# Expert phase: token blocks transposed on the Vector engine in 32×32 squares, with row loads moved to the Activation queue

A Trainium2 kernel in raw Bass, reviewed for correctness before it was run.

## The reference

~~~python
import numpy as np
import jax
import jax.numpy as jnp
def _softmax(x, axis=-1):
    return jax.nn.softmax(x, axis=axis)
def _gelu(x):
    return jax.nn.gelu(x, approximate=True)
def _silu(x):
    return jax.nn.silu(x)
def _sigmoid(x):
    return jax.nn.sigmoid(x)
def _layernorm(x, axis=-1, eps=1e-05):
    m = jnp.mean(x, axis=axis, keepdims=True)
    v = jnp.var(x, axis=axis, keepdims=True)
    return (x - m) / jnp.sqrt(v + eps)
def _scatter_add(tgt, idx, src, axis=0):
    return tgt.at[idx].add(src)
def _segment_sum(src, seg, n):
    return jax.ops.segment_sum(src, seg, n)
kernel_name = 'mk_xattn_ffn_d1_seqx_r4_cb5258'
def setup_inputs(seed: int=0):
    np.random.seed(seed)
    _w = jnp.asarray
    def _rec_inputs():
        import jax
        import jax.numpy as jnp
        _rk = jax.random.key(seed)
        x = 7.22e-05 + 1 * jax.random.normal(jax.random.fold_in(_rk, 1), (64, 128, 256), jnp.float32)
        _lenS = 128 - jax.random.randint(jax.random.fold_in(_rk, 7), (64,), 0, max(1, 128 // 4) + 1, jnp.int32)
        _lenS2 = 128 - jax.random.randint(jax.random.fold_in(_rk, 8), (64,), 0, max(1, 128 // 4) + 1, jnp.int32)
        _ctx_1024P = jax.random.normal(jax.random.fold_in(_rk, 11), (64, 16, 256), jnp.float32)
        _ctx_1024c = jax.random.dirichlet(jax.random.fold_in(_rk, 511), 0.3 * jnp.ones((16,), jnp.float32), (64, 128))
        _ctx_1024t = jnp.einsum('bsk,bkd->bsd', _ctx_1024c, _ctx_1024P)
        _ctx_1024t = _ctx_1024t * jax.lax.rsqrt(jnp.mean(jnp.square(_ctx_1024t)) + 1e-12) * 0.953939
        ctx_1024 = 4.13588e-05 + 0.999923 * (_ctx_1024t + 0.3 * jax.random.normal(jax.random.fold_in(_rk, 611), (64, 128, 256), jnp.float32))
        return (x, ctx_1024)
    x, ctx_1024 = _rec_inputs()
    def _L0_xattn_setup():
        import jax, jax.numpy as jnp
        import numpy as np
        import math
        B, S, D, H = (4, 512, 256, 16)
        DH = D // H
        def _split_heads(x):
            b, s, _ = x.shape
            return x.reshape(b, s, H, DH).transpose(0, 2, 1, 3)
        key = jax.random.key(seed)
        ks = jax.random.split(key, 12)
        sc = 1.0 / math.sqrt(D)
        return {'x_q': jax.random.normal(ks[0], (B, S, D), jnp.float32), 'x_kv': jax.random.normal(ks[1], (B, S, D), jnp.float32), 'W_q': jax.random.normal(ks[2], (D, D), jnp.float32) * sc, 'b_q': jnp.zeros((D,), jnp.float32), 'W_k': jax.random.normal(ks[3], (D, D), jnp.float32) * sc, 'b_k': jnp.zeros((D,), jnp.float32), 'W_v': jax.random.normal(ks[4], (D, D), jnp.float32) * sc, 'b_v': jnp.zeros((D,), jnp.float32), 'W_out': jax.random.normal(ks[5], (D, D), jnp.float32) * sc, 'b_out': jnp.zeros((D,), jnp.float32)}
    _L0_xattn_all = _L0_xattn_setup()
    _L0_xattn_in = {k: v for k, v in _L0_xattn_all.items() if k in ('W_q', 'b_q', 'W_k', 'b_k', 'W_v', 'b_v', 'W_out', 'b_out')}
    del _L0_xattn_all
    def _L0_ffn_setup():
        import jax, jax.numpy as jnp
        import numpy as np
        D = 256
        H = 512
        E = 8
        K = 2
        B, T = (4, 512)
        key = jax.random.key(seed)
        ks = jax.random.split(key, 7)
        s = 0.02
        return {'x': jax.random.normal(ks[0], (B, T, D), dtype=jnp.float32), 'W1': jax.random.normal(ks[1], (E, D, 2 * H), dtype=jnp.float32) * s, 'b1': jnp.zeros((E, 2 * H), dtype=jnp.float32), 'W2': jax.random.normal(ks[2], (E, H, D), dtype=jnp.float32) * s, 'b2': jnp.zeros((E, D), dtype=jnp.float32), 'Wr': jax.random.normal(ks[3], (D, E), dtype=jnp.float32) * s, 'br': jnp.zeros((E,), dtype=jnp.float32)}
    _L0_ffn_all = _L0_ffn_setup()
    _L0_ffn_in = {k: v for k, v in _L0_ffn_all.items() if k in ('W1', 'b1', 'W2', 'b2', 'Wr', 'br')}
    del _L0_ffn_all
    return {'x': x, 'ctx_1024': ctx_1024, 'L0_xattn_W_q': _L0_xattn_in['W_q'], 'L0_xattn_b_q': _L0_xattn_in['b_q'], 'L0_xattn_W_k': _L0_xattn_in['W_k'], 'L0_xattn_b_k': _L0_xattn_in['b_k'], 'L0_xattn_W_v': _L0_xattn_in['W_v'], 'L0_xattn_b_v': _L0_xattn_in['b_v'], 'L0_xattn_W_out': _L0_xattn_in['W_out'], 'L0_xattn_b_out': _L0_xattn_in['b_out'], 'L0_ffn_W1': _L0_ffn_in['W1'], 'L0_ffn_b1': _L0_ffn_in['b1'], 'L0_ffn_W2': _L0_ffn_in['W2'], 'L0_ffn_b2': _L0_ffn_in['b2'], 'L0_ffn_Wr': _L0_ffn_in['Wr'], 'L0_ffn_br': _L0_ffn_in['br']}
def reference(x, ctx_1024, L0_xattn_W_q, L0_xattn_b_q, L0_xattn_W_k, L0_xattn_b_k, L0_xattn_W_v, L0_xattn_b_v, L0_xattn_W_out, L0_xattn_b_out, L0_ffn_W1, L0_ffn_b1, L0_ffn_W2, L0_ffn_b2, L0_ffn_Wr, L0_ffn_br):
    import jax
    import jax.numpy as jnp
    def _L0_xattn_ref(x_q, x_kv, W_q, b_q, W_k, b_k, W_v, b_v, W_out, b_out):
        import jax, jax.numpy as jnp
        import numpy as np
        import math
        B, S, D, H = (4, 512, 256, 16)
        DH = D // H
        def _split_heads(x):
            b, s, _ = x.shape
            return x.reshape(b, s, H, DH).transpose(0, 2, 1, 3)
        q = x_q @ W_q.T + b_q
        k = x_kv @ W_k.T + b_k
        v = x_kv @ W_v.T + b_v
        qh, kh, vh = (_split_heads(q), _split_heads(k), _split_heads(v))
        scale = 1.0 / math.sqrt(DH)
        scores = jnp.einsum('bhqd,bhkd->bhqk', qh, kh) * scale
        attn = jax.nn.softmax(scores, axis=-1)
        ctx = jnp.einsum('bhqk,bhkd->bhqd', attn, vh)
        ctx = ctx.transpose(0, 2, 1, 3).reshape(x_q.shape[0], x_q.shape[1], D)
        return ctx @ W_out.T + b_out
    def _L0_ffn_ref(x, W1, b1, W2, b2, Wr, br):
        import jax, jax.numpy as jnp
        import numpy as np
        D = 256
        H = 512
        E = 8
        K = 2
        B, T = (4, 512)
        Bb, Tt, Dd = x.shape
        xf = x.reshape(-1, Dd)
        logits = xf @ Wr + br
        topk_val, topk_idx = jax.lax.top_k(logits, K)
        scores = jax.nn.softmax(topk_val, axis=-1)
        h = jnp.einsum('nd,edh->enh', xf, W1) + b1[:, None, :]
        a, g = jnp.split(h, 2, axis=-1)
        act = jax.nn.silu(a) * g
        out_e = jnp.einsum('enh,ehd->end', act, W2) + b2[:, None, :]
        out_ne = out_e.transpose(1, 0, 2)
        gathered = jnp.take_along_axis(out_ne, topk_idx[:, :, None], axis=1)
        out = jnp.sum(gathered * scores[:, :, None], axis=1)
        return out.reshape(Bb, Tt, Dd)
    x = x + _L0_xattn_ref(_layernorm(x, axis=-1), ctx_1024, L0_xattn_W_q, L0_xattn_b_q, L0_xattn_W_k, L0_xattn_b_k, L0_xattn_W_v, L0_xattn_b_v, L0_xattn_W_out, L0_xattn_b_out)
    x = x + _L0_ffn_ref(_layernorm(x, axis=-1), L0_ffn_W1, L0_ffn_b1, L0_ffn_W2, L0_ffn_b2, L0_ffn_Wr, L0_ffn_br)
    return x
_drawn_inputs = setup_inputs
def setup_inputs(seed=0):
    import zlib
    import numpy as np
    out = dict(_drawn_inputs(seed))
    spreads = {'L0_xattn_b_q': (0.0, 0.385),
     'L0_xattn_b_k': (0.0, 0.8),
     'L0_xattn_b_v': (0.0, 0.1),
     'L0_xattn_b_out': (0.0, 0.1),
     'L0_ffn_b1': (0.0, 0.8),
     'L0_ffn_b2': (0.0, 0.1),
     'L0_ffn_br': (0.0, 0.1)}
    factors = {'L0_ffn_W1': 3.476, 'L0_ffn_W2': 3.451}
    for name, (base, spread) in spreads.items():
        noise = np.random.default_rng([zlib.crc32(name.encode()), seed]).standard_normal(out[name].shape)
        drawn = base * np.exp(spread * noise) if base else spread * noise
        out[name] = jnp.asarray(drawn.astype(out[name].dtype))
    for name, factor in factors.items():
        out[name] = (out[name] * factor).astype(out[name].dtype)
    return out
~~~

## The kernel before

This version passed the check below.

Parts that the change does not touch are left out, as marked.

~~~python
from contextlib import ExitStack
import concourse.bass as bass
from concourse import mybir
F32 = mybir.dt.float32
F32R = mybir.dt.float32r
BF16 = mybir.dt.bfloat16
I32 = mybir.dt.int32
U32 = mybir.dt.uint32
ALU = mybir.AluOpType
ACT = mybir.ActivationFunctionType
AX_X = mybir.AxisListType.X
P = 128
D = 256
KC = D // P
H = 16
DH = D // H
E = 8
TOPK = 2
F = 512
FC = F // P
EPS = 1e-5
SCALE = DH ** -0.5
GB = 4
LB = 8
HC = 4
NCH = H // HC
ROW = 272
TOK, GATE = D, D + 1
EB = 2 * P
ET = EB // P
C_ID, C_TRI, C_ONE, C_I8, C_BASE, C_THR, C_BLK, C_T8, C_P, C_PAR, C_END = 0, 128, 256, 384, 392, 400, 464, 608, 672, 673, 675
C_BQ, C_BK, C_BV, C_WR, C_ALL = 675, 677, 679, 681, 700
DT = 32
LG, RK = D, D + 32
def sizes(NB):
    T = NB * P
    REG = T + EB
    NBLK = (T * TOPK + E * (EB - 1)) // EB
    return T, REG, NBLK
def moe_layer(nc, x, ctxT, wqT, wkT, wvT, woT, bo, w1, b1, w2, b2, br, cst, out):
    NB = x.shape[0]
    T, REG, NBLK = sizes(NB)
    NI = NB // LB
    assert NB % LB == 0 and NI >= 3
    xs = nc.dram_tensor("routed_rows", (E * REG + EB, ROW), F32, kind="Internal").ap()
    outer = ExitStack()
    with outer:
        def sem(name):
            return outer.enter_context(nc.semaphore(name))
        bank = [outer.enter_context(nc.psum_tensor(f"bank{i}", [P, 512], F32)) for i in range(8)]
        consts = outer.enter_context(nc.sbuf_tensor("consts", [P, C_ALL], F32))
        cm = outer.enter_context(nc.sbuf_tensor("routed_before", [P, GB + 1, E], BF16))
        ones_bf = outer.enter_context(nc.sbuf_tensor("ones_bf", [P, P], BF16))
# ... lines 54 to 59 left out
def attention(nc, sem, bank, consts, ident, ones_bf, cm, s_const, s_carry, NB, NI, REG, xs,
# ... lines 61 to 69 left out
    with ExitStack() as ctx:
        def sb(name, shape, dt):
            return ctx.enter_context(nc.sbuf_tensor(name, shape, dt))
# ... lines 73 to 166 left out
        def _(sp):
# ... lines 168 to 175 left out
            def before():
# ... lines 177 to 185 left out
                for dst, b in ((bob, bo), (brb, br)):
                    sp.dma_start(dst[:], b.rearrange("(o n) -> o n", o=1).to_broadcast([P, b.shape[0]])).then_inc(s_w, 16)
                for t in range(LB, LB + 6):
                    load_x(t)
# ... lines 190 to 211 left out
        def _(pe):
            mm = nc.tensor.matmul
            def split3(dst, a_hi, a_lo, b_hi, b_lo):
                n = len(a_hi)
                for c in range(n):
# ... lines 217 to 219 left out
                return last
            def to_T(t, bk):
                pe.wait_ge(s_xn, count(t))
                for c in range(KC):
                    last = nc.tensor.transpose(bk[:, c * P:(c + 1) * P], xn[:, t % LB, c * P:(c + 1) * P], ident)
                last.then_inc(s_xT, 1)
            def qk_proj(g, o, bk):
                par = g % 2
                if o == 0:
                    pe.wait_ge(s_xl, GB * (g + 1))
                if o == 2:
                    pe.wait_ge(s_clo, KC * (g + 1))
                w, c0, src = (0 if o < 2 else 1), (o % 2) * P, (0 if o < 2 else KC)
                split3(bk[:, :],
                       [w_hi[:, w, c, c0:c0 + P] for c in range(KC)], [w_lo[:, w, c, c0:c0 + P] for c in range(KC)],
                       [t_hi[:, par, src + c, :] for c in range(KC)], [t_lo[:, par, src + c, :] for c in range(KC)]
                       ).then_inc(s_qk, 1)
            def v_proj(t, bk):
                q, par = t % GB, (t // GB) % 2
                pe.wait_ge(s_clo, KC * (t // GB + 1))
# ... lines 240 to 290 left out
            def before():
# ... lines 292 to 297 left out
                for q in range(GB):
                    pe.wait_ge(s_xl, q + 1)
                    to_T(GB + q, bank[q])
                pe.wait_ge(s_wl, 4)
# ... lines 302 to 312 left out
                pe.wait_ge(s_v, GB)
                pe.wait_ge(s_xl, LB)
                to_T(LB, bank[6])
            def slot(t):
# ... lines 317 to 342 left out
                if q == 1 and real(t - 9):
# ... lines 344 to 348 left out
                    mm(bank[4][:, RK:RK + GB * E], ones_bf[:], cm[:, 0:GB, :].rearrange("p b e -> p (b e)"),
                       start=False, stop=True).then_inc(s_rk, 1)
                if real(t - 4):
                    pe.wait_ge(s_nT, count(t - 4))
# ... lines 353 to 371 left out
                if real(t + 9):
                    pe.wait_ge(s_xl, t + 9)
                    to_T(t + 9, bank[6])
                if real(t - 1):
# ... lines 376 to 379 left out
        def _(act):
            def xT_hi(t, bk):
                q, par = t % GB, (t // GB) % 2
                act.wait_ge(s_xT, count(t))
                if q == 0 and real(t - LB):
                    act.wait_ge(s_qk, GB * (t // GB - 1))
                nc.scalar.activation(t_hi[:, par, 0:KC, q * P:(q + 1) * P],
                                     bk[:, 0:D].rearrange("p (c n) -> p c n", c=KC), ACT.Copy).then_inc(s_xh, 1)
            def ctx_hi(g, c):
                act.wait_ge(s_ldc[g % 2], (g // 2 + 1) * 16)
                act.wait_ge(s_vm, GB * (g - 1))
                nc.scalar.activation(t_hi[:, g % 2, KC + c, :], c_in[:, g % 2, c, :], ACT.Copy).then_inc(s_chi, 1)
            def qk_out(g, o, bk):
                par, c = g % 2, o % 2
                act.wait_ge(s_qk, GB * g + o + 1)
# ... lines 395 to 398 left out
                if o < 2:
                    dst = qT0[:, g % 3, :] if o == 0 else qT1[:, g % 2, :]
                    nc.scalar.activation(dst, bk[:, :], ACT.Identity, bias=bqc[:, c:c + 1]).then_inc(s_ev, 1)
                else:
                    for e in range(2):
                        last = nc.scalar.activation(kT[:, par, c, e, :], bk[:, :], ACT.Identity,
                                                    bias=bke[:, c, e:e + 1], scale=consts[:, C_PAR + e:C_PAR + e + 1])
                    last.then_inc(s_ev, 1)
            def v_rows(t, bk):
                act.wait_ge(s_vm, count(t))
                if real(t - LB):
                    act.wait_ge(s_pv, count(t - LB, NCH))
                nc.scalar.activation(va[:, t % LB, :, 0:DH], bk[:, 0:D].rearrange("p (h d) -> p h d", h=H),
                                     ACT.Copy).then_inc(s_v, 1)
            def ln1_norm(t):
                k, h = (t // 2) % 2, t % 2
                act.wait_ge(s_rs1, pairs(t))
                if real(t - LB):
                    act.wait_ge(s_xT, count(t - LB))
                nc.scalar.activation(xn[:, t % LB, :], x_in[:, t % LB, :], ACT.Identity,
                                     bias=nb1[:, k, h:h + 1], scale=rs1[:, k, h:h + 1]).then_inc(s_xn, 1)
# ... lines 420 to 424 left out
            def w_part_hi(n):
                act.wait_ge(s_wn[n], 16)
                nc.scalar.activation(w_hi[:, n], w_in[:, n], ACT.Copy).then_inc(s_wh, 1)
            def before():
                for n, w in enumerate((wqT, wkT, wvT, woT)):
# ... lines 430 to 456 left out
            def slot(t):
# ... lines 458 to 464 left out
                if real(t - 4):
                    act.wait_ge(s_t3, count(t - 4))
                    if real(t - 5):
                        act.wait_ge(s_lg, count(t - 5))
                    nc.scalar.activation(nT[:].rearrange("p c n -> p (c n)"), bank[4][:, 0:D], ACT.Copy).then_inc(s_nT, 1)
                if real(GB * g):
                    qk_out(g, q, bank[5])
# ... lines 472 to 477 left out
                if real(t):
# ... lines 479 to 481 left out
                    nc.scalar.activation(nmT[:, t % 2, :], bank[5][0:2 * H, 0:P // 2].bitcast(BF16),
                                         ACT.Copy).then_inc(s_mT, 1)
                if real(t - 2):
                    act.wait_ge(s_cT, count(t - 2))
                    if real(t - 3):
                        act.wait_ge(s_out, count(t - 3))
                    nc.scalar.activation(ch[:], cT[:], ACT.Copy).then_inc(s_ch, 1)
                if real(t + 4):
                    v_rows(t + 4, bank[7])
# ... lines 491 to 498 left out
        def _(dve):
            V = nc.vector
            def ln1_stats(t):
# ... lines 502 to 511 left out
                V.tensor_scalar(ve1[:], mv1[:, :, 1], EPS, None, ALU.add).then_inc(s_ve1, 1)
            def xT_lo(t, bk):
                q, par = t % GB, (t // GB) % 2
                dve.wait_ge(s_xh, count(t))
                V.tensor_tensor(t_lo[:, par, 0:KC, q * P:(q + 1) * P], bk[:, 0:D].rearrange("p (c n) -> p c n", c=KC),
                                t_hi[:, par, 0:KC, q * P:(q + 1) * P].bitcast(F32), ALU.subtract).then_inc(s_xl, 1)
            def maxima(t, b):
                dve.wait_ge(s_s, count(t, NCH, b + 1))
                V.tensor_reduce(mx[:, t % 2, HC * b:HC * (b + 1)], bank[b][:, :].rearrange("p (h k) -> p h k", h=HC),
                                AX_X, ALU.max).then_inc(s_mx, 1)
            def top2(t):
# ... lines 523 to 527 left out
                for q in range(GB):
                    V.max_index(ix8[:, q, :], mx8[:, q, :], lg[:, b0 + q, :]).then_inc(s_ix, 1)
                V.tensor_tensor(gd[:], mx8[:, :, 1], mx8[:, :, 0], ALU.subtract).then_inc(s_gd, 1)
            def onehots(t):
                n = groups(t)
# ... lines 533 to 578 left out
            def row_ends(t):
# ... lines 580 to 586 left out
                V.tensor_tensor(xr[:, b0:b0 + GB, GATE:GATE + E], gg[:, :, 0, :], gg[:, :, 1, :], ALU.add)
                V.tensor_copy(xr[:, b0:b0 + GB, TOK].bitcast(I32), tokf[:, b0:b0 + GB]).then_inc(s_route, 1)
                V.tensor_scalar(tokf[:, b0:b0 + GB], tokf[:, b0:b0 + GB], float(LB * P), None, ALU.add)
            def w_part_lo(n):
                dve.wait_ge(s_wh, n + 1)
                V.tensor_tensor(w_lo[:, n], w_in[:, n], w_hi[:, n].bitcast(F32), ALU.subtract).then_inc(s_wl, 1)
            def before():
                V.memset(mhalf[:], -0.5)
# ... lines 595 to 628 left out
            def slot(t):
# ... lines 630 to 643 left out
                if real(t):
                    dve.wait_ge(s_nmh, count(t))
                    V.scalar_tensor_tensor(nm[:, 1, :], mx[:, t % 2, :], -1.0, nm[:, 0, :], ALU.mult,
                                           ALU.subtract).then_inc(s_nm, 1)
                if real(t + 8):
                    xT_lo(t + 8, bank[6])
# ... lines 650 to 701 left out
                if t % 2 == 1 and real(t + 11):
                    ln1_stats(t + 11)
                if q == 0 and real(t - 8):
                    carry(t - 8, 3)
            run(before, slot)
        @block.gpsimd
        def _(pool):
            G = nc.gpsimd
            def rstd(s_ve, s_pr, s_done, n, ve, mean, half, minus, rstd, shift):
                pool.wait_ge(s_ve, n)
                G.tensor_tensor(minus, zero[:, 0:half], mean, ALU.subtract).then_inc(s_pr, 1)
                G.tensor_tensor(rstd, ve, mhalf[:, 0:half], ALU.pow).then_inc(s_pr, 1)
                pool.wait_ge(s_pr, 2 * n)
                G.tensor_tensor(shift, minus, rstd, ALU.mult).then_inc(s_done, 1)
# ... lines 716 to 720 left out
            def ctx_lo(g, c):
                pool.wait_ge(s_chi, KC * g + c + 1)
                G.tensor_tensor(t_lo[:, g % 2, KC + c, :], c_in[:, g % 2, c, :], t_hi[:, g % 2, KC + c, :].bitcast(F32),
                                ALU.subtract).then_inc(s_clo, 1)
            def free_rows(t):
                pool.wait_ge(s_sc, count(t, 16 * TOPK))
                pool.sem_inc(s_free, 1)
            def scatter(t):
                for k in range(TOPK):
                    G.indirect_dma_start(out=xs[:, :],
                                         out_offset=bass.IndirectOffsetOnAxis(
                                             ap=dsti[:, (t // GB) % 2, t % GB, k:k + 1], axis=0),
                                         in_=xr[:, t % LB, :], in_offset=None).then_inc(s_sc, 16)
# ... lines 734 to 753 left out
            def slot(t):
                q, g = t % GB, t // GB + 1
                if real(t - 2):
# ... lines 757 to 760 left out
                    G.tensor_tensor(xrb[:, u % 2, :], xres[:, u % 2, :], bob[:], ALU.add).then_inc(s_xb, 1)
                if q % 2 == 1 and real(GB * (g + 1)):
                    ctx_lo(g + 1, q // 2)
                if real(t - 11):
# ... lines 765 to 774 left out
                if real(t - 2):
                    pool.wait_ge(s_ch, count(t - 2))
                    if real(t - 3):
                        pool.wait_ge(s_out, count(t - 3))
                    G.tensor_tensor(cl[:], cT[:], ch[:].bitcast(F32), ALU.subtract).then_inc(s_cl, 1)
                if t % 2 == 1 and real(t + 11):
                    rstd1(t + 11)
                if t == NB + GB + 1:
                    pool.wait_ge(s_route, NB // GB)
                    for b in range(NB - GB, NB):
                        scatter(b)
            run(before, slot)
            pool.wait_ge(s_sc, 16 * TOPK * NB)
def experts(nc, sem, bank, consts, ident, ones_bf, cm, T, REG, NBLK, xs, w1, b1, w2, b2, out):
    U = 4
    NT = NBLK
    NI = -(-NT // U)
    NTH = T // EB
    HM = FC // 2
    with ExitStack() as ctx:
        def sb(name, shape, dt):
            return ctx.enter_context(nc.sbuf_tensor(name, shape, dt))
        w1r = sb("w1_raw", [P, 2, KC, 2 * F], F32)
        w1h = sb("w1_hi", [P, 2, KC, 2 * F], F32R)
        w1l = sb("w1_lo", [P, 2, KC, 2 * F], F32R)
        w2r = sb("w2_raw", [P, E, FC * D], F32)
        w2h = sb("w2_hi", [P, E * FC * D], F32R)
        w2l = sb("w2_lo", [P, E * FC * D], F32R)
        b1r = sb("b1_rows", [E * 2 * FC, P], F32)
        b1T = sb("b1_columns", [P, E * 2 * FC], F32)
        b1c = sb("block_b1", [P, 2, 2 * FC], F32)
        bp = sb("bias_parts", [P, E * D], BF16)
        bsp = sb("bias_split", [P, E * D // P], F32)
        bpt = sb("bias_part_tiles", [P, 3, E * D // P], BF16)
        sel3 = sb("three_ones", [P, P], BF16)
        scratch = sb("table_scratch", [P, (E + 2) * NT], F32)
        cnt = sb("counts", [P, E], F32)
        nbk = sb("blocks_of", [P, E], F32)
        incl = sb("blocks_upto", [P, E], F32)
        flat = scratch[0:1, :]
        ej, st = (flat[:, (E + k) * NT:(E + k + 1) * NT] for k in range(2))
        tab = sb("tables", [1, 2, NT], I32)
        prow = sb("idle_at", [1, E], I32)
        prf = sb("idle_at_f", [1, E], F32)
        xb = sb("block_rows", [P, 2, ET, ROW], F32)
        tk = sb("block_tokens", [P, U, ET], I32)
        gt = sb("block_gates", [P, U, ET], F32)
        pad = xb[:, 1]
        xh = sb("block_T_hi", [P, 2, KC, EB], F32R)
        xl = sb("block_T_lo", [P, 2, KC, EB], F32R)
        sa = sb("silu_a", [P, FC, EB], F32)
        ac = sb("act", [P, FC, EB], F32)
        ah = sb("act_hi", [P, 2, FC, EB], F32R)
        al = sb("act_lo", [P, 2, FC, EB], F32R)
        yg = sb("y_gated", [P, 2, ET, D], F32)
        s_cnt = sem("counts_summed"); s_t = sem("table_step"); s_tab = sem("tables_done")
        s_bl = sem("biases_loaded"); s_bs = sem("bias_step"); s_bd = sem("bias_parts_placed"); s_bz = sem("bias_zeroed")
        s_b1l = sem("b1_rows_loaded"); s_b1t = sem("b1_transposed"); s_b1 = sem("b1_columns_copied")
        s_w2 = [sem(f"w2_expert{e}_loaded") for e in range(E)]; s_w2h = sem("w2_hi_done"); s_w2l = sem("w2_lo_done")
        s_pad = sem("idle_rows_ready"); s_pd = sem("idle_rows_stored")
        s_ld = [sem(f"block_loaded{k}") for k in range(2)]
        s_w1 = [sem(f"block_w1_loaded{k}") for k in range(2)]; s_w1h = sem("block_w1_hi"); s_w1l = sem("block_w1_lo")
        s_meta = sem("block_meta_read"); s_xT = sem("block_T_done"); s_xh = sem("block_hi_done"); s_xl = sem("block_lo_done")
        s_a = sem("up_a_done"); s_g = sem("up_g_done"); s_sa = sem("silu_done"); s_ac = sem("act_done")
        s_ah = sem("act_hi_done"); s_al = sem("act_lo_done"); s_y = sem("down_done"); s_yg = sem("y_gated_done")
        s_add = sem("rows_added"); s_turn = sem("add_turns")
        block = ctx.enter_context(nc.Block())
        def turns(eng, first, slot, last):
# ... lines 843 to 845 left out
            with eng.Fori(1, NI - 1) as i:
                for u in range(U):
                    slot(i, u)
            for u in range(NT - U * (NI - 1)):
                slot(NI - 1, u)
            last(NI - 1, NT - U * (NI - 1))
        def blk(i, u):
            return i * U + u
        def real(i, u):
            return not isinstance(i, int) or 0 <= i * U + u < NT
        def n(i, u, per=1, done=None):
            return i * (U * per) + (u * per + (per if done is None else done))
        def n2(i, u):
            return i * (U // 2 * 16) + (u // 2 + 1) * 16
        def idle_rows(eng, experts):
            for e in experts:
                r = eng.value_load(prow[0:1, e:e + 1], min_val=0, max_val=E * REG - EB)
                eng.dma_start(xs[bass.ds(r, EB), :].rearrange("(t p) c -> p t c", p=P), pad).then_inc(s_pd, 16)
        @block.sync
        def _(sp):
            def load_rows(i, u):
                r = sp.value_load(tab[0:1, 1, bass.ds(blk(i, u), 1)], min_val=0, max_val=E * REG)
                if real(i, u - 2):
                    sp.wait_ge(s_xT, n(i, u - 2))
                    sp.wait_ge(s_meta, n(i, u - 2))
                sp.dma_start(xb[:, u % 2], xs[bass.ds(r, EB), :].rearrange("(t p) c -> p t c", p=P)).then_inc(s_ld[u % 2], 16)
            def load_w1(i, u):
                e = sp.value_load(tab[0:1, 0, bass.ds(blk(i, u), 1)], min_val=0, max_val=E - 1)
                if real(i, u - 2):
                    sp.wait_ge(s_w1h, n(i, u - 2, KC))
                    sp.wait_ge(s_w1l, n(i, u - 2, KC))
                sp.dma_start(w1r[:, u % 2], w1.rearrange("e k n -> (e k) n")[bass.ds(e * D, D), :]
                             .rearrange("(c p) n -> p c n", p=P)).then_inc(s_w1[u % 2], 16)
            def first():
                sp.dma_start(bsp[:], b2.rearrange("e n -> (e n)").rearrange("(p n) -> p n", p=P)).then_inc(s_bl, 16)
                sp.dma_start(b1r[:], b1.rearrange("e (m p) -> (e m) p", p=P)).then_inc(s_b1l, 16)
                for e in range(E):
                    sp.dma_start(w2r[:, e].rearrange("p (c n) -> p c n", c=FC),
                                 w2[e].rearrange("(c p) n -> p c n", p=P)).then_inc(s_w2[e], 16)
                sp.wait_ge(s_pad, 1)
                idle_rows(sp, range(E // 2, E))
                sp.dma_start(out[T:T + EB, :].rearrange("(t p) c -> p t c", p=P), pad[:, :, 0:D]).then_inc(s_pd, 16)
                load_w1(0, 0)
                sp.wait_ge(s_pd, 16 * (E + 2))
                load_rows(0, 0)
                load_rows(0, 1)
                load_w1(0, 1)
                sp.wait_ge(s_bs, 5)
                sp.wait_ge(s_bz, 1)
                for k in range(3):
                    sp.dma_start(bp[k:k + 1, :].rearrange("o (p n) -> o p n", p=P), bpt[:, k, :]).then_inc(s_bd, 16)
            def slot(i, u):
                if real(i, u + 2):
                    load_rows(i, u + 2)
                    load_w1(i, u + 2)
            turns(sp, first, slot, lambda i, u: None)
        @block.tensor
        def _(pe):
            mm = nc.tensor.matmul
            def first():
                mm(bank[0][:, 0:E], ones_bf[:], cm[:, GB, :], start=True, stop=True).then_inc(s_cnt, 1)
                pe.wait_ge(s_b1l, 16)
                nc.tensor.transpose(bank[5][:, 0:E * 2 * FC], b1r[:], ident[0:E * 2 * FC, 0:E * 2 * FC]).then_inc(s_b1t, 1)
                to_T(0, 0)
            def to_T(i, u):
                pe.wait_ge(s_ld[u % 2], n2(i, u))
                if real(i, u - 1):
                    pe.wait_ge(s_xl, n(i, u - 1))
                for c in range(KC):
                    for t in range(ET):
                        last = nc.tensor.transpose(bank[4][:, c * EB + t * P:c * EB + (t + 1) * P],
                                                   xb[:, u % 2, t, c * P:(c + 1) * P], ident)
                last.then_inc(s_xT, 1)
            def up(i, u, bk, half, side):
                k = u % 2
                for m in range(HM):
                    at = side * F + (HM * half + m) * P
                    dst = bk[:, m * EB:(m + 1) * EB]
                    for c in range(KC):
                        mm(dst, w1h[:, k, c, at:at + P], xh[:, k, c, :], start=(c == 0), stop=False)
                        mm(dst, w1h[:, k, c, at:at + P], xl[:, k, c, :], start=False, stop=False)
                        last = mm(dst, w1l[:, k, c, at:at + P], xh[:, k, c, :], start=False, stop=(c == KC - 1))
                return last
            def down(i, u, e):
                pe.wait_ge(s_al, n(i, u, 2))
                for t in range(ET):
                    if real(i, u - 1):
                        pe.wait_ge(s_yg, n(i, u - 1, ET, t + 1))
                    dst = bank[6 + t][:, 0:D]
                    for c in range(FC):
                        h, l = (a[:, u % 2, c, t * P:(t + 1) * P] for a in (ah, al))
                        at = e * (FC * D) + c * D
                        mm(dst, h, w2h[:, bass.ds(at, D)], start=(c == 0), stop=False)
                        mm(dst, h, w2l[:, bass.ds(at, D)], start=False, stop=False)
                        mm(dst, l, w2h[:, bass.ds(at, D)], start=False, stop=False)
                    mm(dst, sel3[:], bp[:, bass.ds(e * D, D)], start=False, stop=True).then_inc(s_y, 1)
            def expert(i, u):
                return pe.value_load(tab[0:1, 0, bass.ds(blk(i, u), 1)], min_val=0, max_val=E - 1)
            def slot(i, u):
                pe.wait_ge(s_xl, n(i, u))
                pe.wait_ge(s_w1l, n(i, u, KC))
                for half in range(2):
                    if real(i, u - 1):
                        pe.wait_ge(s_sa, n(i, u - 1, FC, HM * (half + 1)))
                    up(i, u, bank[2 * half], half, 0).then_inc(s_a, 1)
                    if real(i, u - 1):
                        pe.wait_ge(s_ac, n(i, u - 1, FC, HM * (half + 1)))
                    up(i, u, bank[2 * half + 1], half, 1).then_inc(s_g, 1)
                    if half == 0 and real(i, u + 1):
                        to_T(i, u + 1)
                if real(i, u - 1):
                    if isinstance(i, int) and blk(i, u) == 1:
                        pe.wait_ge(s_w2l, E)
                        pe.wait_ge(s_bd, 16 * 3)
                    down(i, u - 1, expert(i, u - 1))
            def last(i, u):
                down(i, u - 1, expert(i, u - 1))
            turns(pe, first, slot, last)
        @block.scalar
        def _(act):
            def first():
                for e in range(E):
                    act.wait_ge(s_w2[e], 16)
                    nc.scalar.activation(w2h[:, e * FC * D:(e + 1) * FC * D], w2r[:, e, :], ACT.Copy).then_inc(s_w2h, 1)
                act.wait_ge(s_pad, 1)
                idle_rows(act, range(E // 2))
                act.dma_start(xs[E * REG:E * REG + EB, :].rearrange("(t p) c -> p t c", p=P), pad).then_inc(s_pd, 16)
                w1_hi(0, 0)
                x_hi(0, 0)
            def w1_hi(i, u):
                act.wait_ge(s_w1[u % 2], n2(i, u))
                if real(i, u - 2):
                    act.wait_ge(s_g, n(i, u - 2, 2))
                for c in range(KC):
                    nc.scalar.activation(w1h[:, u % 2, c, :], w1r[:, u % 2, c, :], ACT.Copy).then_inc(s_w1h, 1)
            def x_hi(i, u):
                act.wait_ge(s_xT, n(i, u))
                if real(i, u - 2):
                    act.wait_ge(s_g, n(i, u - 2, 2))
                nc.scalar.activation(xh[:, u % 2].rearrange("p c n -> p (c n)"), bank[4][:, :], ACT.Copy).then_inc(s_xh, 1)
            def silu(i, u, half):
                act.wait_ge(s_a, n(i, u, 2, half + 1))
                act.wait_ge(s_meta, n(i, u))
                for m in range(HM):
                    c = HM * half + m
                    if real(i, u - 1):
                        act.wait_ge(s_ac, n(i, u - 1, FC, c + 1))
                    nc.scalar.activation(sa[:, c, :], bank[2 * half][:, m * EB:(m + 1) * EB], ACT.Silu,
                                         bias=b1c[:, u % 2, c:c + 1]).then_inc(s_sa, 1)
            def act_hi(i, u, half):
                act.wait_ge(s_ac, n(i, u, FC, HM * (half + 1)))
                if real(i, u - 2):
                    act.wait_ge(s_y, n(i, u - 2, ET))
                sl = slice(HM * half, HM * (half + 1))
                nc.scalar.activation(ah[:, u % 2, sl, :], ac[:, sl, :], ACT.Copy).then_inc(s_ah, 1)
            def slot(i, u):
                if real(i, u + 1):
                    w1_hi(i, u + 1)
                silu(i, u, 0)
                act_hi(i, u, 0)
                silu(i, u, 1)
                if real(i, u + 1):
                    x_hi(i, u + 1)
                act_hi(i, u, 1)
            turns(act, first, slot, lambda i, u: None)
        @block.vector
        def _(dve):
            V = nc.vector
            V.memset(sel3[:], 0.0).then_inc(s_t, 1)
            V.memset(pad, 0.0).then_inc(s_t, 1)
            dve.wait_ge(s_t, 2)
            V.memset(sel3[0:3, :], 1.0)
            steps = [2]
            def step(ins):
                steps[0] += 1
                ins.then_inc(s_t, 1)
                dve.wait_ge(s_t, steps[0])
            for t in range(ET):
                V.tensor_scalar(pad[:, t, TOK:TOK + 1].bitcast(I32), consts[:, C_P:C_P + 1], float(T + t * P), None, ALU.add)
            dve.wait_ge(s_cnt, 1)
            step(V.tensor_copy(cnt[:], bank[0][:, 0:E]))
# ... lines 1027 to 1040 left out
            step(V.tensor_reduce(st, scr, AX_X, ALU.add))
            step(V.tensor_tensor(st, consts[0:1, C_BLK:C_BLK + NT], st, ALU.subtract))
            step(V.tensor_scalar(st, st, float(EB), None, ALU.mult))
            step(V.scalar_tensor_tensor(st, ej, float(REG), st, ALU.mult, ALU.add))
            step(V.tensor_scalar(tab[:, 1, :], st, float(E * REG), None, ALU.min))
            step(V.tensor_scalar(tab[:, 0, :], ej, float(E - 1), None, ALU.min))
            step(V.tensor_tensor(prf[:], cnt[0:1, :], consts[0:1, C_BASE:C_BASE + E], ALU.add))
            V.tensor_copy(prow[:], prf[:]).then_inc(s_tab, 1)
# ... lines 1049 to 1058 left out
            bstep(V.tensor_copy(bpt[:, 0, :], bsp[:]))
            bstep(V.tensor_tensor(bsp[:], bsp[:], bpt[:, 0, :], ALU.subtract))
            bstep(V.tensor_copy(bpt[:, 1, :], bsp[:]))
            bstep(V.tensor_tensor(bsp[:], bsp[:], bpt[:, 1, :], ALU.subtract))
            bstep(V.tensor_copy(bpt[:, 2, :], bsp[:]))
            def first():
                for e in range(E):
                    dve.wait_ge(s_w2h, e + 1)
                    sl = slice(e * FC * D, (e + 1) * FC * D)
                    V.tensor_tensor(w2l[:, sl], w2r[:, e, :], w2h[:, sl].bitcast(F32), ALU.subtract).then_inc(s_w2l, 1)
                w1_lo(0, 0)
                dve.wait_ge(s_b1, 1)
                meta(0, 0)
                x_lo(0, 0)
            def w1_lo(i, u):
                for c in range(KC):
                    dve.wait_ge(s_w1h, n(i, u, KC, c + 1))
                    V.tensor_tensor(w1l[:, u % 2, c, :], w1r[:, u % 2, c, :], w1h[:, u % 2, c, :].bitcast(F32),
                                    ALU.subtract).then_inc(s_w1l, 1)
            def meta(i, u):
                dve.wait_ge(s_ld[u % 2], n2(i, u))
                if real(i, u - U):
                    dve.wait_ge(s_add, n(i, u - U, 16 * ET))
                V.tensor_copy(tk[:, u % U, :], xb[:, u % 2, :, TOK].bitcast(I32))
                e = dve.value_load(tab[0:1, 0, bass.ds(blk(i, u), 1)], min_val=0, max_val=E - 1)
                for t in range(ET):
                    V.tensor_copy(gt[:, u % U, t:t + 1], xb[:, u % 2, t, bass.ds(e + GATE, 1)])
                V.tensor_copy(b1c[:, u % 2, :], b1T[:, bass.ds(e * (2 * FC), 2 * FC)]).then_inc(s_meta, 1)
            def x_lo(i, u):
                dve.wait_ge(s_xh, n(i, u))
                V.tensor_tensor(xl[:, u % 2].rearrange("p c n -> p (c n)"), bank[4][:, :],
                                xh[:, u % 2].rearrange("p c n -> p (c n)").bitcast(F32), ALU.subtract).then_inc(s_xl, 1)
            def mult(i, u, half):
                dve.wait_ge(s_g, n(i, u, 2, half + 1))
                if real(i, u - 1):
                    dve.wait_ge(s_ah, n(i, u - 1, 2, half + 1))
                for m in range(HM):
                    c = HM * half + m
                    dve.wait_ge(s_sa, n(i, u, FC, c + 1))
                    V.scalar_tensor_tensor(ac[:, c, :], bank[2 * half + 1][:, m * EB:(m + 1) * EB],
                                           b1c[:, u % 2, FC + c:FC + c + 1], sa[:, c, :], ALU.add, ALU.mult).then_inc(s_ac, 1)
            def act_lo(i, u, half):
                dve.wait_ge(s_ah, n(i, u, 2, half + 1))
                sl = slice(HM * half, HM * (half + 1))
                V.tensor_tensor(al[:, u % 2, sl, :], ac[:, sl, :], ah[:, u % 2, sl, :].bitcast(F32),
                                ALU.subtract).then_inc(s_al, 1)
            def gate(i, u):
                dve.wait_ge(s_meta, n(i, u))
                if real(i, u - 2):
                    dve.wait_ge(s_add, n(i, u - 2, 16 * ET))
                for t in range(ET):
                    dve.wait_ge(s_y, n(i, u, ET, t + 1))
                    V.tensor_scalar(yg[:, u % 2, t, :], bank[6 + t][:, 0:D], gt[:, u % U, t:t + 1], None,
                                    ALU.mult).then_inc(s_yg, 1)
            def slot(i, u):
                if real(i, u + 1):
                    w1_lo(i, u + 1)
                mult(i, u, 0)
                if real(i, u + 1):
                    meta(i, u + 1)
                act_lo(i, u, 0)
                mult(i, u, 1)
                if real(i, u + 1):
                    x_lo(i, u + 1)
                act_lo(i, u, 1)
                if real(i, u - 1):
                    gate(i, u - 1)
            turns(dve, first, slot, lambda i, u: gate(i, u - 1))
        @block.gpsimd
        def _(pool):
            nc.gpsimd.memset(bp[:].bitcast(U32), 0).then_inc(s_bz, 1)
            def slot(i, u):
                for t in range(ET):
                    pool.wait_ge(s_yg, n(i, u, ET, t + 1))
                    if t == 0 and real(i, u - 1):
                        pool.wait_ge(s_add, n(i, u - 1, 16 * ET))
                    pool.sem_inc(s_turn, 1)
                    nc.gpsimd.indirect_dma_start(out=out[:, :],
                                                 out_offset=bass.IndirectOffsetOnAxis(ap=tk[:, u % U, t:t + 1], axis=0),
                                                 in_=yg[:, u % 2, t, :], in_offset=None, compute_op=ALU.add).then_inc(s_add, 16)
            turns(pool, lambda: None, slot, lambda i, u: None)
            pool.wait_ge(s_add, 16 * ET * NT)
_INS = ["x", "ctx_1024", "L0_xattn_W_q", "L0_xattn_W_k", "L0_xattn_W_v", "L0_xattn_W_out", "L0_xattn_b_out",
        "L0_ffn_W1", "L0_ffn_b1", "L0_ffn_W2", "L0_ffn_b2", "L0_ffn_br"]
_TRANSPOSED = ("L0_xattn_W_q", "L0_xattn_W_k", "L0_xattn_W_v", "L0_xattn_W_out")
def shape_constants(NB):
    import numpy as np
    T, REG, NBLK = sizes(NB)
# ... lines 1147 to 1151 left out
    c[:, C_I8:C_I8 + E] = np.arange(E)
    c[:, C_BASE:C_BASE + E] = np.arange(E) * REG
    c[:, C_THR:C_THR + NB // ET] = np.arange(NB // ET) * EB
    c[:, C_BLK:C_BLK + 144] = np.arange(144)
    e = np.arange(E)
    c[:, C_T8:C_T8 + E * E] = (e[None, :] <= e[:, None]).reshape(-1)
    c[:, C_P] = r
    for e in range(2):
        c[:, C_PAR + e] = (r // DH) % 2 == e
    return c
def kernel(**inputs):
    import numpy as _np
    import concourse.bacc as _bacc
    from concourse.bass_utils import run_bass_kernel_spmd as _run
    nc = _bacc.Bacc("TRN2", target_bir_lowering=False, num_devices=1)
    arrays, args = {}, []
    NB = inputs["x"].shape[0]
# ... lines 1169 to 1180 left out
    for name, a in laid.items():
        arrays[f"in_{name}"] = a
        args.append(nc.dram_tensor(f"in_{name}", a.shape, mybir.dt.from_np(a.dtype), kind="ExternalInput").ap())
    args.append(nc.dram_tensor("out_rows", (NB * P + EB, D), F32, kind="ExternalOutput").ap())
    moe_layer(nc, *args)
    r = _run(nc, [arrays], core_ids=[0])
    return r.results[0]["out_rows"][:NB * P].reshape(NB, P, D)
~~~

## The change

The change takes the transposes of each 256-token expert block off TensorE and out of PSUM. Four DMAs place the rows so that independent 32×32 squares line up, and one Vector-engine transpose turns them into `xT`. W1 is loaded with the same permutation of the contraction dimension, so the product is unchanged. Row loads move from the sync queue to the Activation queue, token and gate columns get their own tile `xm`, and the idle rows get their own tile `pad_t`.

~~~diff
--- before.py
+++ after.py
@@ -790,8 +790,10 @@
     NT = NBLK
     NI = -(-NT // U)
     NTH = T // EB
     HM = FC // 2
+    NJ = EB // DT
+    NP = P // DT
     with ExitStack() as ctx:
         def sb(name, shape, dt):
             return ctx.enter_context(nc.sbuf_tensor(name, shape, dt))
         w1r = sb("w1_raw", [P, 2, KC, 2 * F], F32)
@@ -815,14 +817,17 @@
         ej, st = (flat[:, (E + k) * NT:(E + k + 1) * NT] for k in range(2))
         tab = sb("tables", [1, 2, NT], I32)
         prow = sb("idle_at", [1, E], I32)
         prf = sb("idle_at_f", [1, E], F32)
-        xb = sb("block_rows", [P, 2, ET, ROW], F32)
+        xb = sb("block_rows", [P, 2, NJ, KC, DT], F32)
+        xm = sb("block_marks", [P, 2, ET, ROW - D], F32)
+        xT = sb("block_T", [P, NJ, KC, DT], F32)
+        pad_t = sb("idle_rows", [P, ET, ROW], F32)
         tk = sb("block_tokens", [P, U, ET], I32)
         gt = sb("block_gates", [P, U, ET], F32)
-        pad = xb[:, 1]
-        xh = sb("block_T_hi", [P, 2, KC, EB], F32R)
-        xl = sb("block_T_lo", [P, 2, KC, EB], F32R)
+        pad = pad_t[:]
+        xh = sb("block_T_hi", [P, 2, NJ, KC, DT], F32R)
+        xl = sb("block_T_lo", [P, 2, NJ, KC, DT], F32R)
         sa = sb("silu_a", [P, FC, EB], F32)
         ac = sb("act", [P, FC, EB], F32)
         ah = sb("act_hi", [P, 2, FC, EB], F32R)
         al = sb("act_lo", [P, 2, FC, EB], F32R)
@@ -854,29 +859,24 @@
         def real(i, u):
             return not isinstance(i, int) or 0 <= i * U + u < NT
         def n(i, u, per=1, done=None):
             return i * (U * per) + (u * per + (per if done is None else done))
-        def n2(i, u):
-            return i * (U // 2 * 16) + (u // 2 + 1) * 16
+        def n2(i, u, parts):
+            return i * (U // 2 * 16 * parts) + (u // 2 + 1) * 16 * parts
         def idle_rows(eng, experts):
             for e in experts:
                 r = eng.value_load(prow[0:1, e:e + 1], min_val=0, max_val=E * REG - EB)
                 eng.dma_start(xs[bass.ds(r, EB), :].rearrange("(t p) c -> p t c", p=P), pad).then_inc(s_pd, 16)
         @block.sync
         def _(sp):
-            def load_rows(i, u):
-                r = sp.value_load(tab[0:1, 1, bass.ds(blk(i, u), 1)], min_val=0, max_val=E * REG)
-                if real(i, u - 2):
-                    sp.wait_ge(s_xT, n(i, u - 2))
-                    sp.wait_ge(s_meta, n(i, u - 2))
-                sp.dma_start(xb[:, u % 2], xs[bass.ds(r, EB), :].rearrange("(t p) c -> p t c", p=P)).then_inc(s_ld[u % 2], 16)
             def load_w1(i, u):
                 e = sp.value_load(tab[0:1, 0, bass.ds(blk(i, u), 1)], min_val=0, max_val=E - 1)
                 if real(i, u - 2):
                     sp.wait_ge(s_w1h, n(i, u - 2, KC))
                     sp.wait_ge(s_w1l, n(i, u - 2, KC))
-                sp.dma_start(w1r[:, u % 2], w1.rearrange("e k n -> (e k) n")[bass.ds(e * D, D), :]
-                             .rearrange("(c p) n -> p c n", p=P)).then_inc(s_w1[u % 2], 16)
+                w = w1.rearrange("e k n -> (e k) n")[bass.ds(e * D, D), :].rearrange("(p c i) n -> c p i n", c=KC, i=DT)
+                for c in range(KC):
+                    sp.dma_start(w1r[:, u % 2, c, :], w[c]).then_inc(s_w1[u % 2], 16)
             def first():
                 sp.dma_start(bsp[:], b2.rearrange("e n -> (e n)").rearrange("(p n) -> p n", p=P)).then_inc(s_bl, 16)
                 sp.dma_start(b1r[:], b1.rearrange("e (m p) -> (e m) p", p=P)).then_inc(s_b1l, 16)
                 for e in range(E):
@@ -885,19 +885,15 @@
                 sp.wait_ge(s_pad, 1)
                 idle_rows(sp, range(E // 2, E))
                 sp.dma_start(out[T:T + EB, :].rearrange("(t p) c -> p t c", p=P), pad[:, :, 0:D]).then_inc(s_pd, 16)
                 load_w1(0, 0)
-                sp.wait_ge(s_pd, 16 * (E + 2))
-                load_rows(0, 0)
-                load_rows(0, 1)
                 load_w1(0, 1)
                 sp.wait_ge(s_bs, 5)
                 sp.wait_ge(s_bz, 1)
                 for k in range(3):
                     sp.dma_start(bp[k:k + 1, :].rearrange("o (p n) -> o p n", p=P), bpt[:, k, :]).then_inc(s_bd, 16)
             def slot(i, u):
                 if real(i, u + 2):
-                    load_rows(i, u + 2)
                     load_w1(i, u + 2)
             turns(sp, first, slot, lambda i, u: None)
         @block.tensor
         def _(pe):
@@ -905,27 +901,17 @@
             def first():
                 mm(bank[0][:, 0:E], ones_bf[:], cm[:, GB, :], start=True, stop=True).then_inc(s_cnt, 1)
                 pe.wait_ge(s_b1l, 16)
                 nc.tensor.transpose(bank[5][:, 0:E * 2 * FC], b1r[:], ident[0:E * 2 * FC, 0:E * 2 * FC]).then_inc(s_b1t, 1)
-                to_T(0, 0)
-            def to_T(i, u):
-                pe.wait_ge(s_ld[u % 2], n2(i, u))
-                if real(i, u - 1):
-                    pe.wait_ge(s_xl, n(i, u - 1))
-                for c in range(KC):
-                    for t in range(ET):
-                        last = nc.tensor.transpose(bank[4][:, c * EB + t * P:c * EB + (t + 1) * P],
-                                                   xb[:, u % 2, t, c * P:(c + 1) * P], ident)
-                last.then_inc(s_xT, 1)
             def up(i, u, bk, half, side):
                 k = u % 2
                 for m in range(HM):
                     at = side * F + (HM * half + m) * P
-                    dst = bk[:, m * EB:(m + 1) * EB]
+                    dst = bk[:, m * EB:(m + 1) * EB].rearrange("p (j k) -> p j k", k=DT)
                     for c in range(KC):
-                        mm(dst, w1h[:, k, c, at:at + P], xh[:, k, c, :], start=(c == 0), stop=False)
-                        mm(dst, w1h[:, k, c, at:at + P], xl[:, k, c, :], start=False, stop=False)
-                        last = mm(dst, w1l[:, k, c, at:at + P], xh[:, k, c, :], start=False, stop=(c == KC - 1))
+                        mm(dst, w1h[:, k, c, at:at + P], xh[:, k, :, c, :], start=(c == 0), stop=False)
+                        mm(dst, w1h[:, k, c, at:at + P], xl[:, k, :, c, :], start=False, stop=False)
+                        last = mm(dst, w1l[:, k, c, at:at + P], xh[:, k, :, c, :], start=False, stop=(c == KC - 1))
                 return last
             def down(i, u, e):
                 pe.wait_ge(s_al, n(i, u, 2))
                 for t in range(ET):
@@ -950,10 +936,8 @@
                     up(i, u, bank[2 * half], half, 0).then_inc(s_a, 1)
                     if real(i, u - 1):
                         pe.wait_ge(s_ac, n(i, u - 1, FC, HM * (half + 1)))
                     up(i, u, bank[2 * half + 1], half, 1).then_inc(s_g, 1)
-                    if half == 0 and real(i, u + 1):
-                        to_T(i, u + 1)
                 if real(i, u - 1):
                     if isinstance(i, int) and blk(i, u) == 1:
                         pe.wait_ge(s_w2l, E)
                         pe.wait_ge(s_bd, 16 * 3)
@@ -969,21 +953,37 @@
                     nc.scalar.activation(w2h[:, e * FC * D:(e + 1) * FC * D], w2r[:, e, :], ACT.Copy).then_inc(s_w2h, 1)
                 act.wait_ge(s_pad, 1)
                 idle_rows(act, range(E // 2))
                 act.dma_start(xs[E * REG:E * REG + EB, :].rearrange("(t p) c -> p t c", p=P), pad).then_inc(s_pd, 16)
+                act.wait_ge(s_pd, 16 * (E + 2))
+                load_rows(0, 0)
+                load_rows(0, 1)
                 w1_hi(0, 0)
                 x_hi(0, 0)
+                load_rows(0, 2)
+            def load_rows(i, u):
+                r = act.value_load(tab[0:1, 1, bass.ds(blk(i, u), 1)], min_val=0, max_val=E * REG)
+                if real(i, u - 2):
+                    act.wait_ge(s_xT, n(i, u - 2))
+                    act.wait_ge(s_meta, n(i, u - 2))
+                rows = xs[bass.ds(r, EB), :]
+                for p in range(NP):
+                    act.dma_start(xb[p * DT:(p + 1) * DT, u % 2].rearrange("k j c i -> k j (c i)"),
+                                  rows[:, p * KC * DT:(p + 1) * KC * DT].rearrange("(j k) m -> k j m", k=DT)
+                                  ).then_inc(s_ld[u % 2], 16)
+                act.dma_start(xm[:, u % 2], rows[:, D:ROW].rearrange("(t p) c -> p t c", p=P)).then_inc(s_ld[u % 2], 16)
             def w1_hi(i, u):
-                act.wait_ge(s_w1[u % 2], n2(i, u))
+                act.wait_ge(s_w1[u % 2], n2(i, u, KC))
                 if real(i, u - 2):
                     act.wait_ge(s_g, n(i, u - 2, 2))
                 for c in range(KC):
                     nc.scalar.activation(w1h[:, u % 2, c, :], w1r[:, u % 2, c, :], ACT.Copy).then_inc(s_w1h, 1)
             def x_hi(i, u):
                 act.wait_ge(s_xT, n(i, u))
                 if real(i, u - 2):
                     act.wait_ge(s_g, n(i, u - 2, 2))
-                nc.scalar.activation(xh[:, u % 2].rearrange("p c n -> p (c n)"), bank[4][:, :], ACT.Copy).then_inc(s_xh, 1)
+                nc.scalar.activation(xh[:, u % 2].rearrange("p j c k -> p (j c k)"),
+                                     xT[:].rearrange("p j c k -> p (j c k)"), ACT.Copy).then_inc(s_xh, 1)
             def silu(i, u, half):
                 act.wait_ge(s_a, n(i, u, 2, half + 1))
                 act.wait_ge(s_meta, n(i, u))
                 for m in range(HM):
@@ -1006,8 +1006,10 @@
                 silu(i, u, 1)
                 if real(i, u + 1):
                     x_hi(i, u + 1)
                 act_hi(i, u, 1)
+                if real(i, u + 3):
+                    load_rows(i, u + 3)
             turns(act, first, slot, lambda i, u: None)
         @block.vector
         def _(dve):
             V = nc.vector
@@ -1067,28 +1069,36 @@
                     sl = slice(e * FC * D, (e + 1) * FC * D)
                     V.tensor_tensor(w2l[:, sl], w2r[:, e, :], w2h[:, sl].bitcast(F32), ALU.subtract).then_inc(s_w2l, 1)
                 w1_lo(0, 0)
                 dve.wait_ge(s_b1, 1)
+                square(0, 0)
                 meta(0, 0)
                 x_lo(0, 0)
             def w1_lo(i, u):
                 for c in range(KC):
                     dve.wait_ge(s_w1h, n(i, u, KC, c + 1))
                     V.tensor_tensor(w1l[:, u % 2, c, :], w1r[:, u % 2, c, :], w1h[:, u % 2, c, :].bitcast(F32),
                                     ALU.subtract).then_inc(s_w1l, 1)
             def meta(i, u):
-                dve.wait_ge(s_ld[u % 2], n2(i, u))
                 if real(i, u - U):
                     dve.wait_ge(s_add, n(i, u - U, 16 * ET))
-                V.tensor_copy(tk[:, u % U, :], xb[:, u % 2, :, TOK].bitcast(I32))
+                V.tensor_copy(tk[:, u % U, :], xm[:, u % 2, :, TOK - D].bitcast(I32))
                 e = dve.value_load(tab[0:1, 0, bass.ds(blk(i, u), 1)], min_val=0, max_val=E - 1)
                 for t in range(ET):
-                    V.tensor_copy(gt[:, u % U, t:t + 1], xb[:, u % 2, t, bass.ds(e + GATE, 1)])
+                    V.tensor_copy(gt[:, u % U, t:t + 1], xm[:, u % 2, t, bass.ds(e + (GATE - D), 1)])
                 V.tensor_copy(b1c[:, u % 2, :], b1T[:, bass.ds(e * (2 * FC), 2 * FC)]).then_inc(s_meta, 1)
+            def square(i, u):
+                dve.wait_ge(s_ld[u % 2], n2(i, u, NP + 1))
+                if real(i, u - 1):
+                    dve.wait_ge(s_xl, n(i, u - 1))
+                V.transpose(xT[:].rearrange("p j c k -> p (j c k)"),
+                            xb[:, u % 2].rearrange("p j c i -> p (j c i)")).then_inc(s_xT, 1)
             def x_lo(i, u):
                 dve.wait_ge(s_xh, n(i, u))
-                V.tensor_tensor(xl[:, u % 2].rearrange("p c n -> p (c n)"), bank[4][:, :],
-                                xh[:, u % 2].rearrange("p c n -> p (c n)").bitcast(F32), ALU.subtract).then_inc(s_xl, 1)
+                if real(i, u - 2):
+                    dve.wait_ge(s_g, n(i, u - 2, 2))
+                V.tensor_tensor(xl[:, u % 2].rearrange("p j c k -> p (j c k)"), xT[:].rearrange("p j c k -> p (j c k)"),
+                                xh[:, u % 2].rearrange("p j c k -> p (j c k)").bitcast(F32), ALU.subtract).then_inc(s_xl, 1)
             def mult(i, u, half):
                 dve.wait_ge(s_g, n(i, u, 2, half + 1))
                 if real(i, u - 1):
                     dve.wait_ge(s_ah, n(i, u - 1, 2, half + 1))
@@ -1112,8 +1122,9 @@
                                     ALU.mult).then_inc(s_yg, 1)
             def slot(i, u):
                 if real(i, u + 1):
                     w1_lo(i, u + 1)
+                    square(i, u + 1)
                 mult(i, u, 0)
                 if real(i, u + 1):
                     meta(i, u + 1)
                 act_lo(i, u, 0)
~~~

## The check

The check is the build for the chip, then a run in the instruction-level simulator with its race detector on. The run must end, and the outputs must be finite and agree with the reference within bounds. The ways it can end:

A. it passes
B. a data race: two accesses to the same memory (SBUF, PSUM or DRAM) that nothing orders, a PSUM bank conflict among them
C. a semaphore race: a wait that different increments can meet, or an increment or clear that is not ordered with a wait and can change what the wait sees
D. deadlock or hang: instructions wait on each other for ever, whether the build finds the cycle, the simulator stops, or the run times out
E. NaN or inf turns up in an output or on the way
F. wrong values: finite, but they differ from the reference by more than the check allows
G. a read of memory that was never written or still holds another tile's data, or an access out of bounds
H. the build refuses the kernel: no space, an operand or instruction that the hardware rules do not allow, or a check of the builder such as low-precision accumulation
I. the chip stops the program with an error

## The review, before the run

**Layout.** The row DMAs put `rows[j*32+k, p*64+c*32+i]` at `xb[p*32+k, j, c, i]`. VectorE transposes 32×32 blocks independently (the Trainium skill, "VectorE: DVE Perf Modes"), so `xT[p*32+i, j, c, k]` holds feature `p*64+c*32+i` of token `j*32+k`. W1's `"(p c i) n -> c p i n"` puts that same feature on partition `p*32+i` of chunk `c`. `xh[:, k, :, c, :]` and `dst` are both `[128, 8, 32]`, so output columns are tokens 0..255 in order. That agrees with `down` and with the `(t p)` order of `xm`. `TOK - D` is 0 and `GATE - D` is 1, both inside 16 columns.

**Load counts.** Each row load is four square DMAs plus `xm`, 80 per load. `n2(i, u, NP + 1)` gives `160*i + 80*(u//2+1)`, which matches two loads per parity per trip. W1 is two DMAs, 32 per load, and `n2(i, u, KC)` agrees. The next load on a semaphore waits for `s_xT`, or for `s_w1h` and `s_w1l`, of the block two earlier. Only one group is therefore in flight per semaphore.

**Trips.** T is 8192, so NT is 71, NI is 18 and the tail has three slots. `first` loads blocks 0, 1 and 2; slots 0..67 load 3..70. The loop's largest load is 16·4+3+3 = 70, which exists, and the tail's `real(17, 3)` is false.

**Buffers.**
- `xb`: read by `square`; the overwrite waits on `s_xT` two blocks back.
- `xm`: read by `meta`, which follows `square` and its `s_ld` wait on the same engine; the overwrite waits on `s_meta`.
- `xT`: read by `x_hi` and `x_lo`. `square(i,u+1)` waits `s_xl` of u, and that `x_lo` had waited `s_xh`, so both readers are finished.
- `xh` and `xl`: both writers wait `s_g, n(i, u - 2, 2)`, the last of that block's up products.
- `pad_t` no longer aliases `xb[:, 1]`. All ten idle stores still precede every row read through `act.wait_ge(s_pd, 16 * (E + 2))`.
- `tab` on the Activation engine is read after `s_pad`, the same order the sync engine relied on.

**Deadlock.** `load_rows(0, 2)` needs `meta(0,0)`, which comes before `x_lo(0,0)` on the Vector engine and needs nothing later from Activation. At the end of slot u, Activation waits for `square(u+1)` and `meta(u+1)`. Both lie in the Vector engine's slot u and need only earlier loads, this slot's `w1_hi` and `silu(u, 0)`, and older adds. The Vector engine's `x_lo` and `act_lo` need `x_hi` and `act_hi`, which Activation issues before that wait. No cycle appears.

**PSUM.** `bank[4]` drops out of this phase. The up groups still run one after another within a bank, so the start flags behave as before.

**Space.** xb, xm, xT and pad_t replace a 4352-byte xb with 8576 bytes, a net 4224. The visible tiles come to about 205,000 bytes per partition. The SBUF page of the Trainium skill gives about 208 KiB usable, or 212,992 bytes, so it fits.

**Uninitialised data and numerics.** The four DMAs fill all 128×512 elements of a half of `xb`. Together with `xm` they read the same DRAM columns as before. The hi/lo split and its three products are unchanged; only the order of summation over features differs.

**Doubtful.** The least trusted line is `sp.dma_start(w1r[:, u % 2, c, :], w[c])`: destination `[128, 1024]`, source `[4, 32, 1024]`. Element counts and linear order agree. The passing version already had unequal ranks in `bp[k:k + 1, :]` as `[1, 128, 16]` against `[128, 16]`, though a unit dimension is weaker evidence. Blocking on the DRAM side is what the DMA page of the Trainium skill recommends, and the SBUF side keeps its partitions in dim 0. Next are the builder's acceptance of a float32 `V.transpose` over `[128, 512]` and of float32r matmuls with two free dimensions. The inner run of 32 is contiguous and even, so nothing visible forbids either.

Chances: A 73%, B 4%, C 2%, D 3%, E 1%, F 4%, G 2%, H 10%, I 1%.
Forecast: A.

## The result

The version passed the check. It also gave the right result on a Trainium2 chip.

## Which parts matter

Each of these was run through the same check:

- the change without its part at lines 923 to 955 (from `dst = bk[:, m * EB:(m + 1) * EB]`) of the kernel before: was refused by the build ("AssertionError: matmul output free dimension mismatch: expected 64 (rhs free dimension), but got 256 /   line 949, in _: turns(pe, first, slot, last) /   line 850, in turns: slot(0, u)")

## Why

The passed check and the correct chip run settle the result. Only one part was tested by leaving it out, so most of the mechanism below rests on the code.

**Storage order and the matmuls.** `xh` and `xl` changed from `[P, 2, KC, EB]` to `[P, 2, NJ, KC, DT]`. The new reads `xh[:, k, :, c, :]` give 8·32 = 256 columns in token order, and `dst` is viewed as `[128, 8, 32]`. With the old lines kept there, `xh[:, k, c, :]` takes square row `j = c` and yields KC·DT = 64 columns. The build refused exactly that: "expected 64 (rhs free dimension), but got 256". That run shows that this slip is caught by shape.

**Feature permutation.** After `V.transpose`, partition `p*32+i` of chunk `c` holds feature `p*64+c*32+i`. W1 is loaded with `"(p c i) n -> c p i n"`, which puts the same feature there. Keeping the feature order of the old `"(c p) n -> p c n"` in the two DMAs would leave every shape valid and multiply unlike features, which would give finite wrong values (not run).

**Load counts.** Each block issues four square DMAs and one for `xm`, each adding 16, so 80 per load. `square` waits `n2(i, u, NP + 1)`, which grows by 80 per load of a parity and by 160 per trip. The next load of that parity waits `s_xT` of the block two earlier, so two groups never share the semaphore in flight. A wait of `NP` parts could pass at 64, for the first block, with data still moving (not run). W1 has two DMAs per load and waits with `KC` parts.

**Reuse of buffers.** `square` overwrites `xT` only after `dve.wait_ge(s_xl, n(i, u - 1))`. The `x_lo` behind it had waited `s_xh`, so both readers are done. `xb` and `xm` are reloaded after `s_xT` and `s_meta`. `meta` lost its own `s_ld` wait, but `square` stands before it on the Vector engine both in `first` and in `slot`. With the two swapped, `meta` could read `xm` before it landed (not run). The new `s_g` wait in `x_lo` repeats what `x_hi` had already waited for.

**Place of the loads.** In Activation's slot u, `w1_hi(i, u + 1)` and then `silu(u, 0)` come first and `load_rows(i, u + 3)` last. The load waits for `meta(u+1)`, which the Vector engine issues after `mult(u, 0)`, and that needs `silu(u, 0)`. Put at the head of the slot, the load would wait for a `silu` behind itself, which is a deadlock (not run).

**Idle rows.** Ten stores add 160 to `s_pd`. `act.wait_ge(s_pd, 16 * (E + 2))` holds the first row read until all have landed, including the sync engine's. Without it, reads of `routed_rows` could meet stores still in flight (not run).

**Space.** The visible tiles come to about 205,000 bytes per partition.

The evidence does not settle which of these waits the race detector would have missed had they been dropped. The left-out lines, among them the increments of `s_pad` and `s_b1`, are not seen here.

## On a chip

This version also gave the right result on a Trainium2 chip, so the float32 square transpose and the Activation-queue loads worked there at least once. A simulator pass, and one correct chip result, leave open other engine and DMA timings and other inputs. For those the support here is the code and, for timings, the race detector that was on in the check.

## The review in hindsight

The forecast was right. The step that decided it was tracing one element through both loads: feature `p*64+c*32+i` reaches the same partition and chunk in `xT` and in W1. A mistake there could have kept every shape valid. The count of 80 per row load against `n2(i, u, NP + 1)`, with the largest loop load at block 70, closed the semaphore doubts.

The place it trusted least was the W1 copy between shapes of unequal rank. The build accepted it, as it did the float32 `V.transpose` and the matmuls with two free dimensions.

One step was thinner than written. The deadlock paragraph says that `square(u+1)` and `meta(u+1)` need only earlier loads, `w1_hi`, `silu(u, 0)` and older adds. Yet `meta(u+1)` follows `mult(u, 0)`, which also waits `s_g` from TensorE's slot u and `s_ah` of the block before. Behind TensorE's own earlier slots, its first half needs `s_xl` and `s_w1l` of block u and the release of its banks by block u−1, all issued before, so the conclusion stands.

## What to carry to other kernels

When a transpose is replaced by a block-wise one, trace one element's index through both matmul operands, because a wrong permutation of the contraction can keep every shape valid. Change a tile's storage order and all its readers together; here the build refused the half-made change because the free sizes, 64 and 256, differed. When one DMA becomes several on one semaphore, scale every wait on it and, where a wait takes the count of one group, make sure that the next group cannot start before that full count has been waited for, since an intermediate value does not tell which bytes have landed.
